# Fused decoder layer in raw Bass: reordering of attention and context steps on TensorE and ScalarE, with extra warm-up matmuls up to the first expert

A Trainium2 kernel in raw Bass, reviewed for correctness before it was run.

## The reference

~~~python
import numpy as np
import jax
import jax.numpy as jnp
def _softmax(x, axis=-1):
    return jax.nn.softmax(x, axis=axis)
def _gelu(x):
    return jax.nn.gelu(x, approximate=True)
def _silu(x):
    return jax.nn.silu(x)
def _sigmoid(x):
    return jax.nn.sigmoid(x)
def _layernorm(x, axis=-1, eps=1e-05):
    m = jnp.mean(x, axis=axis, keepdims=True)
    v = jnp.var(x, axis=axis, keepdims=True)
    return (x - m) / jnp.sqrt(v + eps)
def _scatter_add(tgt, idx, src, axis=0):
    return tgt.at[idx].add(src)
def _segment_sum(src, seg, n):
    return jax.ops.segment_sum(src, seg, n)
kernel_name = 'mk_decoder_preln_d1_seqx_r8_ec0aa5'
def setup_inputs(seed: int=0):
    np.random.seed(seed)
    _w = jnp.asarray
    def _rec_inputs():
        import jax
        import jax.numpy as jnp
        _rk = jax.random.key(seed)
        x = -0.000125 + 0.9999 * jax.random.normal(jax.random.fold_in(_rk, 1), (2, 256, 256), jnp.float32)
        _lenS = 256 - jax.random.randint(jax.random.fold_in(_rk, 7), (2,), 0, max(1, 256 // 4) + 1, jnp.int32)
        _lenS2 = 512 - jax.random.randint(jax.random.fold_in(_rk, 8), (2,), 0, max(1, 512 // 4) + 1, jnp.int32)
        _ctx_2048P = jax.random.normal(jax.random.fold_in(_rk, 11), (2, 16, 256), jnp.float32)
        _ctx_2048c = jax.random.dirichlet(jax.random.fold_in(_rk, 511), 0.3 * jnp.ones((16,), jnp.float32), (2, 512))
        _ctx_2048t = jnp.einsum('bsk,bkd->bsd', _ctx_2048c, _ctx_2048P)
        _ctx_2048t = _ctx_2048t * jax.lax.rsqrt(jnp.mean(jnp.square(_ctx_2048t)) + 1e-12) * 0.953939
        ctx_2048 = -0.000514642 + 1.00011 * (_ctx_2048t + 0.3 * jax.random.normal(jax.random.fold_in(_rk, 611), (2, 512, 256), jnp.float32))
        _validS = jnp.arange(256)[None, :] < _lenS[:, None]
        _validS2 = jnp.arange(512)[None, :] < _lenS2[:, None]
        _causal = jnp.tril(jnp.ones((256, 256), dtype=bool))
        mask_BxS2_bk0 = jnp.logical_not(jnp.broadcast_to(_validS2[:, :], (2, 512)))
        return (x, ctx_2048, mask_BxS2_bk0)
    x, ctx_2048, mask_BxS2_bk0 = _rec_inputs()
    def _L0_attn_setup():
        import jax, jax.numpy as jnp
        import numpy as np
        N_HEADS = 16
        key = jax.random.key(seed)
        ks = jax.random.split(key, 9)
        B, S, D = (2, 256, 256)
        s = 0.02
        return {'X': jax.random.normal(ks[0], (B, S, D), jnp.float32), 'Wq': jax.random.normal(ks[1], (D, D), jnp.float32) * s, 'bq': jax.random.normal(ks[2], (D,), jnp.float32) * s, 'Wk': jax.random.normal(ks[3], (D, D), jnp.float32) * s, 'bk': jax.random.normal(ks[4], (D,), jnp.float32) * s, 'Wv': jax.random.normal(ks[5], (D, D), jnp.float32) * s, 'bv': jax.random.normal(ks[6], (D,), jnp.float32) * s, 'Wo': jax.random.normal(ks[7], (D, D), jnp.float32) * s, 'bo': jax.random.normal(ks[8], (D,), jnp.float32) * s}
    _L0_attn_all = _L0_attn_setup()
    _L0_attn_in = {k: v for k, v in _L0_attn_all.items() if k in ('Wq', 'bq', 'Wk', 'bk', 'Wv', 'bv', 'Wo', 'bo')}
    del _L0_attn_all
    def _L0_xattn_setup():
        import jax, jax.numpy as jnp
        import numpy as np
        key = jax.random.key(seed)
        k1, k2, k3 = jax.random.split(key, 3)
        B, S, D, M = (8, 256, 256, 128)
        hidden_states = jax.random.normal(k1, (B, S, D), dtype=jnp.float32)
        memory_tokens = jax.random.normal(k2, (B, M, D), dtype=jnp.float32)
        memory_mask = jax.random.randint(k3, (B, M), 0, 2).astype(jnp.bool_)
        return {'hidden_states': hidden_states, 'memory_tokens': memory_tokens, 'memory_mask': memory_mask}
    _L0_xattn_all = _L0_xattn_setup()
    _L0_xattn_in = {k: v for k, v in _L0_xattn_all.items() if k in ()}
    del _L0_xattn_all
    def _L0_ffn_setup():
        import jax, jax.numpy as jnp
        import numpy as np
        ALPHA = 1.702
        LIMIT = 7.0
        TOP_K = 4
        B, S, H = (1, 128, 256)
        E, D = (16, 256)
        key = jax.random.key(seed)
        ks = jax.random.split(key, 7)
        s = 0.02
        return {'hidden_states': jax.random.normal(ks[0], (B, S, H), dtype=jnp.float32), 'router_weight': jax.random.normal(ks[1], (E, H), dtype=jnp.float32) * s, 'router_bias': jax.random.normal(ks[2], (E,), dtype=jnp.float32) * s, 'gate_up_proj': jax.random.normal(ks[3], (E, H, 2 * D), dtype=jnp.float32) * s, 'gate_up_proj_bias': jax.random.normal(ks[4], (E, 2 * D), dtype=jnp.float32) * s, 'down_proj': jax.random.normal(ks[5], (E, D, H), dtype=jnp.float32) * s, 'down_proj_bias': jax.random.normal(ks[6], (E, H), dtype=jnp.float32) * s}
    _L0_ffn_all = _L0_ffn_setup()
    _L0_ffn_in = {k: v for k, v in _L0_ffn_all.items() if k in ('router_weight', 'router_bias', 'gate_up_proj', 'gate_up_proj_bias', 'down_proj', 'down_proj_bias')}
    del _L0_ffn_all
    return {'x': x, 'ctx_2048': ctx_2048, 'mask_BxS2_bk0': mask_BxS2_bk0, 'L0_attn_Wq': _L0_attn_in['Wq'], 'L0_attn_bq': _L0_attn_in['bq'], 'L0_attn_Wk': _L0_attn_in['Wk'], 'L0_attn_bk': _L0_attn_in['bk'], 'L0_attn_Wv': _L0_attn_in['Wv'], 'L0_attn_bv': _L0_attn_in['bv'], 'L0_attn_Wo': _L0_attn_in['Wo'], 'L0_attn_bo': _L0_attn_in['bo'], 'L0_ffn_router_weight': _L0_ffn_in['router_weight'], 'L0_ffn_router_bias': _L0_ffn_in['router_bias'], 'L0_ffn_gate_up_proj': _L0_ffn_in['gate_up_proj'], 'L0_ffn_gate_up_proj_bias': _L0_ffn_in['gate_up_proj_bias'], 'L0_ffn_down_proj': _L0_ffn_in['down_proj'], 'L0_ffn_down_proj_bias': _L0_ffn_in['down_proj_bias']}
def reference(x, ctx_2048, mask_BxS2_bk0, L0_attn_Wq, L0_attn_bq, L0_attn_Wk, L0_attn_bk, L0_attn_Wv, L0_attn_bv, L0_attn_Wo, L0_attn_bo, L0_ffn_router_weight, L0_ffn_router_bias, L0_ffn_gate_up_proj, L0_ffn_gate_up_proj_bias, L0_ffn_down_proj, L0_ffn_down_proj_bias):
    import jax
    import jax.numpy as jnp
    def _L0_attn_ref(X, Wq, bq, Wk, bk, Wv, bv, Wo, bo):
        import jax, jax.numpy as jnp
        import numpy as np
        N_HEADS = 16
        B, S, D = X.shape
        H = N_HEADS
        d_head = D // H
        scale = jnp.asarray(1.0 / np.sqrt(np.sqrt(d_head)), X.dtype)
        Q = (X @ Wq.T + bq).reshape(B, S, H, d_head) * scale
        K = (X @ Wk.T + bk).reshape(B, S, H, d_head) * scale
        V = (X @ Wv.T + bv).reshape(B, S, H, d_head)
        scores = jnp.einsum('bqhd,bkhd->bhqk', Q, K)
        causal = jnp.tril(jnp.ones((S, S), bool))
        scores = jnp.where(causal[None, None], scores, -jnp.inf)
        attn = jax.nn.softmax(scores.astype(jnp.float32), axis=-1).astype(X.dtype)
        out = jnp.einsum('bhqk,bkhd->bqhd', attn, V).reshape(B, S, D)
        return out @ Wo.T + bo
    def _L0_xattn_ref(hidden_states, memory_tokens, memory_mask):
        import jax, jax.numpy as jnp
        import numpy as np
        B, S, D = hidden_states.shape
        scale = 1.0 / jnp.sqrt(jnp.asarray(D, hidden_states.dtype))
        scores = jnp.einsum('bsd,bmd->bsm', hidden_states, memory_tokens) * scale
        neg_inf = jnp.asarray(-1e+30, scores.dtype)
        scores = jnp.where(memory_mask[:, None, :], scores, neg_inf)
        attn = jax.nn.softmax(scores, axis=-1)
        readout = jnp.einsum('bsm,bmd->bsd', attn, memory_tokens)
        valid_b = jnp.any(memory_mask, axis=-1)
        out = jnp.where(valid_b[:, None, None], readout, jnp.zeros_like(readout))
        return out
    def _L0_ffn_ref(hidden_states, router_weight, router_bias, gate_up_proj, gate_up_proj_bias, down_proj, down_proj_bias):
        import jax, jax.numpy as jnp
        import numpy as np
        ALPHA = 1.702
        LIMIT = 7.0
        TOP_K = 4
        B, S, H = (1, 128, 256)
        E, D = (16, 256)
        batch, seq, hdim = hidden_states.shape
        x = hidden_states.reshape(-1, hdim)
        T = x.shape[0]
        logits = x @ router_weight.T + router_bias
        top_val, top_idx = jax.lax.top_k(logits, TOP_K)
        top_val = jax.nn.softmax(top_val, axis=-1)
        router_scores = jnp.zeros_like(logits).at[jnp.arange(T)[:, None], top_idx].set(top_val)
        gate_up = jnp.einsum('th,ehd->etd', x, gate_up_proj) + gate_up_proj_bias[:, None, :]
        gate = gate_up[..., ::2]
        up = gate_up[..., 1::2]
        gate = jnp.minimum(gate, LIMIT)
        up = jnp.clip(up, -LIMIT, LIMIT)
        glu = gate * jax.nn.sigmoid(gate * ALPHA)
        out = jnp.einsum('etd,edh->eth', (up + 1.0) * glu, down_proj) + down_proj_bias[:, None, :]
        out = out * router_scores.T[:, :, None]
        out = out.sum(axis=0)
        return out.reshape(batch, seq, hdim)
    x = x + _L0_attn_ref(_layernorm(x, axis=-1), L0_attn_Wq, L0_attn_bq, L0_attn_Wk, L0_attn_bk, L0_attn_Wv, L0_attn_bv, L0_attn_Wo, L0_attn_bo)
    x = x + _L0_xattn_ref(_layernorm(x, axis=-1), ctx_2048, mask_BxS2_bk0)
    x = x + _L0_ffn_ref(_layernorm(x, axis=-1), L0_ffn_router_weight, L0_ffn_router_bias, L0_ffn_gate_up_proj, L0_ffn_gate_up_proj_bias, L0_ffn_down_proj, L0_ffn_down_proj_bias)
    return x
_drawn_inputs = setup_inputs
def setup_inputs(seed=0):
    import zlib
    import numpy as np
    out = dict(_drawn_inputs(seed))
    spreads = {}
    factors = {'L0_attn_Wq': 8.0,
     'L0_attn_bq': 8.0,
     'L0_attn_Wk': 8.0,
     'L0_attn_bk': 64.0,
     'L0_attn_Wv': 3.89,
     'L0_attn_bv': 8.0,
     'L0_attn_Wo': 3.657,
     'L0_attn_bo': 3.177,
     'L0_ffn_router_bias': 8.0,
     'L0_ffn_gate_up_proj_bias': 43.906,
     'L0_ffn_down_proj_bias': 6.436,
     'L0_ffn_gate_up_proj': 3.075,
     'L0_ffn_down_proj': 2.695}
    for name, (base, spread) in spreads.items():
        noise = np.random.default_rng([zlib.crc32(name.encode()), seed]).standard_normal(out[name].shape)
        drawn = base * np.exp(spread * noise) if base else spread * noise
        out[name] = jnp.asarray(drawn.astype(out[name].dtype))
    for name, factor in factors.items():
        out[name] = (out[name] * factor).astype(out[name].dtype)
    return out
~~~

## The kernel before

This version passed the check below.

Parts that the change does not touch are left out, as marked.

~~~python
from contextlib import ExitStack
import concourse.bass as bass
from concourse import mybir
F32 = mybir.dt.float32
F32R = mybir.dt.float32r
BF16 = mybir.dt.bfloat16
U8 = mybir.dt.uint8
ALU = mybir.AluOpType
ACT = mybir.ActivationFunctionType
AX = mybir.AxisListType
P = 128
B, S, D = 2, 256, 256
M = 512
H, DH = 16, 16
E, F = 16, 256
TOP_K = 4
T = B * S
NC = T // P
QC = S // P
KD = D // P
KM = M // P
HG = 4
NG = H // HG
G8 = P // DH
BLK = 3
HP = 32
EPS = 1e-5
ALPHA, LIMIT = 1.702, 7.0
NEG = -1e30
GU = 2 * F * KD
DW = D * KD
def decoder_layer(nc, x_d, ctx_d, ctxT_d, wqkv_d, wo_d, params_d, rows_d, mask_d, dbias_d, we_d, out_d):
    ctx = ExitStack()
    with ctx:
        def sb(name, shape, dt=F32):
            return ctx.enter_context(nc.sbuf_tensor(name, shape, dt))
        def sem(name):
            return ctx.enter_context(nc.semaphore(name))
        PS = ctx.enter_context(nc.psum_tensor("PS", [P, 8, 512], F32))
# ... lines 40 to 109 left out
        XH = sb("XH", [P, KD, T], F32R)
        XL = sb("XL", [P, KD, T], F32R)
# ... lines 112 to 115 left out
        HH = [sb(f"HH{i}", [P, KD, T], F32R) for i in range(2)]
        HL = [sb(f"HL{i}", [P, KD, T], F32R) for i in range(2)]
# ... lines 118 to 155 left out
        XS_BANK, XT_BANK, XV_BANK = (7, 2, 4, 5), (3, 4, 6, 3), (1, 2, 4, 5)
        NV = 2 * B * NG
        TAIL = 2 * NG + 3
# ... lines 159 to 201 left out
            g = nc.gpsimd
            g.memset(warm[:, :], 0.0).then_inc(warm_done, 1)
            g.memset(half[:, :], -0.5)
            link(g.memset(ident[:, :], 0.0))
            g.affine_select(out=ident[:, :], in_=ident[:, :], compare_op=ALU.not_equal, fill=1.0, base=0,
                            pattern=[[-1, P]], channel_multiplier=1).then_inc(ident_done, 1)
            link(g.memset(causal[:, :], 0.0))
            link(g.affine_select(out=causal[:, :], in_=causal[:, :], compare_op=ALU.is_ge, fill=NEG, base=0,
                                 pattern=[[-1, P]], channel_multiplier=1))
            pool.wait_ge(ident_done, 1)
            g.tensor_copy(ident_bf[:, :], ident[:, :])
            link(g.memset(headmask[:, :], DH ** -0.25))
            link(g.affine_select(out=headmask[:, :], in_=headmask[:, :], compare_op=ALU.is_ge, fill=0.0, base=0,
                                 pattern=[[-DH, G8]], channel_multiplier=1))
            g.affine_select(out=headmask[:, :], in_=headmask[:, :], compare_op=ALU.is_ge, fill=0.0, base=DH - 1,
                            pattern=[[DH, G8]], channel_multiplier=-1).then_inc(mask_done, 1)
            g.memset(ones_bf[:, :], 1.0)
            g.memset(ones_f[:, :], 1.0)
            g.memset(one1[:, :], 1.0)
            g.memset(vp[:, :, :, DH:HP], 1.0)
            def rstds(n):
                rows_ = slice(0, NC) if n == 0 else slice((n - 1) % B * QC, (n - 1) % B * QC + QC)
                pool.wait_ge(stat_done, n + 1)
                g.tensor_tensor(rstd[:, rows_], ve[:, rows_], half[:, rows_], ALU.pow).then_inc(rstd_done, 1)
            rstds(0)
            pool.wait_ge(row_in, 16)
            pool.wait_ge(x_in, 16)
            for c in range(NC):
                i = g.tensor_tensor(xb[:, c, :], x[:, c, :], bo_b, ALU.add)
            i.then_inc(xb_done, 1)
            def low_gate_up(e, slot):
                wait(pool, whg_done, e + 1)
                wait(pool, gu_done, (e - 1) * 4)
                g.tensor_tensor(WLg[slot][:, :, :, :].rearrange("p k g f -> p (k g f)"), raw_g[slot][:, :],
                                WHg[slot][:, :, :, :].rearrange("p k g f -> p (k g f)").bitcast(F32), ALU.subtract
                                ).then_inc(wlg_done, 1)
            def low_down(e, slot):
                wait(pool, whd_done, e + 1)
                wait(pool, y_done, (e - 1) * 2)
                g.tensor_tensor(WLd[slot][:, :, :].rearrange("p k d -> p (k d)"), raw_w[slot][:, :],
                                WHd[slot][:, :, :].rearrange("p k d -> p (k d)").bitcast(F32), ALU.subtract
                                ).then_inc(wld_done, 1)
            low_gate_up(0, 0)
            low_down(0, 0)
            low_gate_up(1, 1)
            for n in range(1, 5):
                rstds(n)
            def expert(e, slot, pair):
                for m in range(2):
                    pool.wait_ge(sig_done, e * 2 + (m + 1))
                    wait(pool, hid_done, e * 2 + (m - 1))
                    g.tensor_tensor(glu[:, m, :], gcl[:, m, :], sig[:, m, :], ALU.mult).then_inc(glu_done, 1)
                if not isinstance(e, int) or e + 2 < E:
                    low_gate_up(e + 2, slot)
                if not isinstance(e, int) or e + 1 < E:
                    low_down(e + 1, 1 - slot)
            all_experts(pool, expert)
        @block.scalar
        def _(act):
            a = nc.scalar
            act.dma_start(rows[:, :], rows_d.rearrange("(a n) -> a n", a=1).to_broadcast([P, 2 * D + E])).then_inc(row_in, 16)
            act.dma_start(params[:, :], params_d).then_inc(param_in, 16)
            act.dma_start(mask8[:, :], mask_d.rearrange("(a n) -> a n", a=1)).then_inc(mask_in, 16)
            act.dma_start(dbias[:, :], dbias_d).then_inc(dbias_in, 16)
            a.preload_act_table_set("natural_log_exp_and_others")
            act.wait_ge(lnT_done, 2)
            a.activation(xT[:, :, S:T], PS[:, 1, :].rearrange("p (k n) -> p k n", k=KD), ACT.Copy).then_inc(xT_done[1], 1)
            def high_gate_up(e, slot, pair):
                act.wait_ge(raw_g_in[slot], pair * 16 + 16)
                wait(act, gu_done, (e - 1) * 4)
                a.activation(WHg[slot][:, :, :, :].rearrange("p k g f -> p (k g f)"), raw_g[slot][:, :], ACT.Copy
                             ).then_inc(whg_done, 1)
            def high_down(e, slot, pair):
                act.wait_ge(raw_w_in[slot], pair * 16 + 16)
                wait(act, y_done, (e - 1) * 2)
                a.activation(WHd[slot][:, :, :].rearrange("p k d -> p (k d)"), raw_w[slot][:, :], ACT.Copy
                             ).then_inc(whd_done, 1)
            high_gate_up(0, 0, 0)
            high_down(0, 0, 0)
            high_gate_up(1, 1, 0)
            def exps(v):
                act.wait_ge(max_done, v + 1)
                if v >= 2:
                    act.wait_ge(pT_done, v - 1)
                for qc, cols in ((0, slice(0, P)), (1, slice(P, BLK * P))):
                    for j in range(2):
                        i = a.activation(pr[:, v % 2, j, cols], PS[:, 2 * (v % 3) + j, cols], ACT.Exp,
                                         bias=nmax[:, v % 2, qc, j:j + 1])
                i.then_inc(exp_done, 1)
            def context_exp(c):
                act.wait_ge(xbias_done, c + 1)
                if c >= 2:
                    act.wait_ge(xpT_done, c - 1)
                a.activation(xp[c % 2], PS[:, XS_BANK[c], :], ACT.Exp, bias=xbias[:, c:c + 1], scale=D ** -0.5,
                             accum_out=xsum[:, c:c + 1]).then_inc(xexp_done, 1)
            def context_take(c):
                act.wait_ge(xpT_done, c + 1)
                if c >= 2:
                    act.wait_ge(xav_done, c - 1)
                a.activation(xpt[c % 2].rearrange("p h q -> p (h q)"), PS[:, XT_BANK[c], :], ACT.Copy
                             ).then_inc(xpt_done, 1)
            for v in range(NV + 2):
                if v < NV:
                    exps(v)
                if 1 <= v <= NV:
                    w = v - 1
                    act.wait_ge(pT_done, w + 1)
                    if w >= 4:
                        act.wait_ge(av_done, w // 2 - 1)
                    a.activation(pt[:, w // 2 % 2, 2 * (w % 2) + 1, :, :].rearrange("p c q -> p (c q)"),
                                 PS[:, 2 * (w % 3) + 1, 0:BLK * P], ACT.Copy).then_inc(pt_done[1], 1)
                if v >= 3 and v % 2 == 1:
                    u = (v - 3) // 2
                    b, hg = divmod(u, NG)
                    act.wait_ge(av_done, u + 1)
                    a.activation(osum[:, hg, b * S:(b + 1) * S], PS[:, 6, 0:S], ACT.Copy).then_inc(o_done, 1)
                if v == NV:
                    context_exp(0)
            context_exp(1)
            context_take(0)
            context_take(1)
            def take_turned(dst, b, bank, n, done):
                act.wait_ge(lnT_done, n)
                a.activation(dst[:, :, b * S:(b + 1) * S], PS[:, bank, :].rearrange("p (k n) -> p k n", k=KD), ACT.Copy
                             ).then_inc(done, 1)
            def high_x(b):
                act.wait_ge(xT_done[b], 3)
                a.activation(XH[:, :, b * S:(b + 1) * S], xT[:, :, b * S:(b + 1) * S], ACT.Copy).then_inc(xh_done, 1)
            take_turned(attT, 1, 7, 5, attT_done[1])
            take_turned(xT, 1, 7, 6, xT_done[1])
            context_exp(2)
            take_turned(xT, 0, 0, 7, xT_done[0])
            context_exp(3)
            context_take(2)
            high_x(0)
            context_take(3)
            take_turned(xT, 1, 6, 8, xT_done[1])
            high_x(1)
            act.wait_ge(dlog_done, 1)
            a.activation(elog[:, :, :], dlog[:, :, :], ACT.Exp).then_inc(elog_done, 1)
            def expert(e, slot, pair):
                for m in range(2):
                    act.wait_ge(gcl_done, e * 2 + (m + 1))
                    wait(act, glu_done, e * 2 + (m - 1))
                    a.activation(sig[:, m, :], gcl[:, m, :], ACT.Sigmoid, scale=ALPHA).then_inc(sig_done, 1)
                def high(m):
                    act.wait_ge(hid_done, e * 2 + (m + 1))
                    wait(act, y_done, (e - 1) * 2)
                    a.activation(HH[slot][:, m, :], hid[:, m, :], ACT.Copy).then_inc(hh_done, 1)
                high(0)
                if not isinstance(e, int) or e + 2 < E:
                    high_gate_up(e + 2, slot, pair + 1)
                high(1)
                if not isinstance(e, int) or e + 1 < E:
                    high_down(e + 1, 1 - slot, pair + slot)
            all_experts(act, expert)
        @block.vector
        def _(dve):
            v_ = nc.vector
            step = [0]
            def link(ins):
                step[0] += 1
                ins.then_inc(dve_step, 1)
                dve.wait_ge(dve_step, step[0])
            def row_stats(src, c):
                v_.bn_stats(stats[:, c, :], src[:, c, :]).then_inc(bn_done, 1)
            def variances(n, chunks):
                dve.wait_ge(bn_done, NC if n == 0 else NC + n * QC)
                for c in chunks:
                    i = v_.bn_aggr(mv[:, c, :], stats[:, c, :])
                link(i)
                cs = slice(chunks[0], chunks[-1] + 1)
                v_.tensor_scalar(ve[:, cs], mv[:, cs, 1], EPS, None, ALU.add).then_inc(stat_done, 1)
            def normalise(src, n, chunks):
                dve.wait_ge(rstd_done, n + 1)
                for c in chunks:
                    v_.tensor_scalar(xn[:, c, :], src[:, c, :], mv[:, c, 0:1], rstd[:, c:c + 1], ALU.subtract, ALU.mult
                                     ).then_inc(xn_done, 1)
            dve.wait_ge(x_in, 16)
            for c in range(NC):
                row_stats(x, c)
            variances(0, range(NC))
            normalise(x, 0, range(NC))
            dve.wait_ge(lnT_done, 1)
            v_.tensor_copy(xT[:, :, 0:S], PS[:, 0, :].rearrange("p (k n) -> p k n", k=KD)).then_inc(xT_done[0], 1)
            dve.wait_ge(param_in, 16)
            v_.tensor_scalar(bup1[:, :, :], gub[:, :, 1, :], 1.0, None, ALU.add)
            dve.wait_ge(mask_in, 16)
            link(v_.tensor_copy(maskf[:, :], mask8[:, :]))
            v_.tensor_scalar(pen[:, :], maskf[:, :], -1.0, -NEG, ALU.add, ALU.mult).then_inc(pen_done, 1)
            v_.tensor_reduce(valid1[:, :], maskf[:, :].rearrange("p (b m) -> p b m", b=B), AX.X, ALU.max).then_inc(pen_done, 1)
            def take_keys(m):
                dve.wait_ge(k_ps, m + 1)
                for r in range(2):
                    i = v_.tensor_scalar(kpar[:, m, r, :], PS[:, 4 + m, :], bk[:, m:m + 1], parity[:, r:r + 1], ALU.add, ALU.mult)
                i.then_inc(k_done, 1)
            def take_queries(m):
                dve.wait_ge(q_ps, m + 1)
                v_.tensor_scalar(qT[:, m, :], PS[:, 2 + m, :], bq[:, m:m + 1], DH ** -0.25, ALU.add, ALU.mult
                                 ).then_inc(q_done, 1)
            dve.wait_ge(mask_done, 1)
            v_.tensor_reduce(parity[:, :], headmask[:, :].rearrange("p (i r) -> p r i", r=2), AX.X, ALU.add).then_inc(parity_done, 1)
            dve.wait_ge(parity_done, 1)
            take_keys(0)
            take_keys(1)
            take_queries(0)
            take_queries(1)
            dve.wait_ge(row_in, 16)
            def take_values(b):
                for c in range(b * QC, (b + 1) * QC):
                    dve.wait_ge(v_ps, c // 2 * 2 + 2)
                    v_.tensor_tensor(vp[:, c, :, 0:DH], PS[:, 6 + c // 2, (c % 2) * D:(c % 2 + 1) * D].rearrange("p (h d) -> p h d", d=DH),
                                     bv_b.rearrange("p (h d) -> p h d", d=DH), ALU.add).then_inc(v_done, 1)
            take_values(0)
            def outputs(b, qc, bank):
                dve.wait_ge(back_done, b * QC + qc + 1)
                heads = PS[:, bank, :].rearrange("p (h i) -> p h i", i=HP)
                link(v_.reciprocal(rsum[:, qc, :], heads[:, :, DH]))
                v_.tensor_tensor(att[:, b * QC + qc, :].rearrange("p (h i) -> p h i", i=DH), heads[:, :, 0:DH],
                                 rsum[:, qc, :].unsqueeze(2).to_broadcast([P, H, DH]), ALU.mult).then_inc(att_done, 1)
            def residual(b, j, place):
                dve.wait_ge(proj_done, b * QC + j + 1)
                link(v_.tensor_tensor(x2[:, b * QC + j, :], place, xb[:, b * QC + j, :], ALU.add))
                row_stats(x2, b * QC + j)
            def context_max(c):
                dve.wait_ge(xs_done, c + 1)
                link(v_.tensor_reduce(xmax[:, c:c + 1], PS[:, XS_BANK[c], :], AX.X, ALU.max))
                v_.tensor_scalar(xbias[:, c:c + 1], xmax[:, c:c + 1], -(D ** -0.5), None, ALU.mult).then_inc(xbias_done, 1)
            def context_weight(c):
                dve.wait_ge(xexp_done, c + 1)
                link(v_.reciprocal(xrec[:, c:c + 1], xsum[:, c:c + 1]))
                link(v_.tensor_tensor(xrv[:, c:c + 1], xrec[:, c:c + 1], valid[:, c // QC:c // QC + 1], ALU.mult))
            def context_out(c):
                dve.wait_ge(xav_done, c + 1)
                v_.scalar_tensor_tensor(out=x3[:, c, :], in0=PS[:, XV_BANK[c], 0:D], scalar=xrv[:, c:c + 1],
                                        in1=x2[:, c, :], op0=ALU.mult, op1=ALU.add).then_inc(x3_done, 1)
            def context_stats(c):
                dve.wait_ge(x3_done, c + 1)
                row_stats(x3, c)
            for v in range(NV + 2):
                if v < NV:
                    dve.wait_ge(sc_done, v + 1)
                    if v >= 2:
                        dve.wait_ge(exp_done, v - 1)
                    for qc, cols in ((0, slice(0, P)), (1, slice(P, BLK * P))):
                        i = v_.tensor_reduce(nmax[:, v % 2, qc, :], PS[:, 2 * (v % 3):2 * (v % 3) + 2, cols], AX.X, ALU.max, negate=True)
                    i.then_inc(max_done, 1)
                if v == TAIL + 3:
                    normalise(x2, 1, (0, 1))
                if v == TAIL + 4:
# ... lines 452 to 542 left out
            def expert(e, slot, pair):
# ... lines 544 to 565 left out
                clamp_gate(1)
                if isinstance(e, int) and e == 0:
                    dve.wait_ge(scoreT_ps, 1)
                    v_.tensor_copy(scoreT[:, :], PS[0:E, 5, :]).then_inc(scoreT_done, 1)
# ... lines 570 to 572 left out
                product(1)
                if isinstance(e, int) and e == 0:
                    low(1)
                    for c in range(NC):
                        dve.wait_ge(dbias_ps, c // 2 * 2 + 2)
                        v_.tensor_tensor(acc[:, c, :], PS[:, 6 + c // 2, (c % 2) * D:(c % 2 + 1) * D], x3[:, c, :], ALU.add
                                         ).then_inc(acc_done, 1)
                elif isinstance(e, int) and e == E - 1:
                    low(1)
                    weighted_sum(e - 1, 1 - slot, range(NC))
# ... lines 583 to 587 left out
            weighted_sum(E - 1, (E - 1) % 2, range(NC))
        @block.tensor
        def _(pe):
            t = nc.tensor
            def transposes(src, b, bank, ready, count):
                for j in range(QC):
                    pe.wait_ge(ready, count - QC + j + 1)
                    for k in range(KD):
                        i = t.transpose(PS[:, bank, (k * 2 + j) * P:(k * 2 + j + 1) * P],
                                        src[:, b * QC + j, k * P:(k + 1) * P], ident[:, :])
                i.then_inc(lnT_done, 1)
            pe.wait_ge(warm_done, 1)
            def keep_warm(bank, n):
                for _ in range(n):
                    t.matmul(PS[:, bank, :], warm[:, 0:P], warm[:, :], start=True, stop=True)
            keep_warm(7, 16)
            pe.wait_ge(ident_done, 1)
            for b in range(B):
                transposes(xn, b, b, xn_done, (b + 1) * QC)
            for b in range(B):
                pe.wait_ge(xT_done[b], 1)
            for j, bank, done in ((1, 4, k_ps), (0, 2, q_ps)):
                pe.wait_ge(qkv_in[j], 16)
                for m in range(KD):
                    for k in range(KD):
                        i = t.matmul(PS[:, bank + m, :], wqkv[:, j, k, m * P:(m + 1) * P], xT[:, k, :], start=(k == 0), stop=(k == KD - 1))
                    i.then_inc(done, 1)
            def project_values(b):
                for c in range(b * QC, (b + 1) * QC):
                    for k in range(KD):
                        i = t.matmul(PS[:, 6 + c // 2, (c % 2) * D:(c % 2 + 1) * D], xT[:, k, c * P:(c + 1) * P], wqkv[:, 2, k, :],
                                     start=(k == 0), stop=(k == KD - 1))
                    i.then_inc(v_ps, 1)
            pe.wait_ge(qkv_in[2], 16)
            project_values(0)
            pe.wait_ge(q_done, KD)
            def scores(v):
                u, pair = divmod(v, 2)
                b, hg = divmod(u, NG)
                g, r = divmod(hg, 2)
                if v < 2:
                    pe.wait_ge(k_done, KD)
                if v >= 3:
                    for j in range(2):
                        pe.wait_ge(pt_done[j], v - 2)
                for j in range(2):
                    diagonal = PS[:, 2 * (v % 3) + j, :].rearrange("p (a k) -> p a k", a=2)[:, :, 0:P]
                    t.matmul(diagonal, ident_bf[:, :], causal[:, :].unsqueeze(1).to_broadcast([P, 2, P]), start=True, stop=False,
                             skip_group_check=True)
                for qc, cols in ((0, slice(0, P)), (1, slice(P, BLK * P))):
                    for j in range(2):
                        rows_ = slice(HP * (2 * pair + j), HP * (2 * pair + j + 1))
                        i = t.matmul(PS[:, 2 * (v % 3) + j, cols], qT[rows_, g, b * S + qc * P:b * S + (qc + 1) * P],
                                     kpar[rows_, g, r, b * S:b * S + (qc + 1) * P], start=False, stop=True,
                                     skip_group_check=True)
                i.then_inc(sc_done, 1)
            def turn(v):
                pe.wait_ge(exp_done, v + 1)
                for j in range(2):
                    for n in range(BLK):
                        i = t.transpose(PS[:, 2 * (v % 3) + j, n * P:(n + 1) * P], pr[:, v % 2, j, n * P:(n + 1) * P], ident[:, :])
                i.then_inc(pT_done, 1)
            def values(u):
                b, hg = divmod(u, NG)
                if u % NG == 0:
                    pe.wait_ge(v_done, QC * (b + 1))
                for j in range(2):
                    pe.wait_ge(pt_done[j], 2 * u + 2)
                if u >= 1:
                    pe.wait_ge(o_done, u)
                for n, (qc, kc) in enumerate(((0, 0), (1, 0), (1, 1))):
                    for h in range(HG):
                        i = t.matmul(PS[HP * h:HP * (h + 1), 6, qc * P:(qc + 1) * P], vp[:, b * QC + kc, hg * HG + h, :],
                                     pt[:, u % 2, h, n, :], start=(kc == 0), stop=(kc == qc))
                i.then_inc(av_done, 1)
            def turn_back(b, qc, bank):
                pe.wait_ge(o_done, (b + 1) * NG)
                for hg in range(NG):
                    i = t.transpose(PS[:, bank, hg * P:(hg + 1) * P], osum[:, hg, b * S + qc * P:b * S + (qc + 1) * P], ident[:, :])
                i.then_inc(back_done, 1)
            def project(b, places):
                pe.wait_ge(attT_done[b], 1)
                for j in range(QC):
                    c = b * QC + j
                    for k in range(KD):
                        i = t.matmul(places[j], attT[:, k, c * P:(c + 1) * P], wo[:, k, :],
                                     start=(k == 0), stop=(k == KD - 1))
                    i.then_inc(proj_done, 1)
            def context_scores(c):
                b = c // QC
                pe.wait_ge(xT_done[b], 2)
                for k in range(KD):
                    t.matmul(PS[:, XS_BANK[c], :], xT[:, k, c * P:(c + 1) * P], ctxT[:, b * KD + k, :], start=(k == 0), stop=False)
                t.matmul(PS[:, XS_BANK[c], :], ones_bf[:, :], pen[:, b * M:(b + 1) * M], start=False, stop=True
                         ).then_inc(xs_done, 1)
            def context_turn(c):
                pe.wait_ge(xexp_done, c + 1)
                for j in range(KM):
                    i = t.transpose(PS[:, XT_BANK[c], j * P:(j + 1) * P], xp[c % 2][:, j * P:(j + 1) * P], ident[:, :])
                i.then_inc(xpT_done, 1)
            def context_values(c):
                pe.wait_ge(xpt_done, c + 1)
                for j in range(KM):
                    i = t.matmul(PS[:, XV_BANK[c], 0:D], xpt[c % 2][:, j, :], ctx_sb[:, (c // QC) * KM + j, :],
                                 start=(j == 0), stop=(j == KM - 1))
                i.then_inc(xav_done, 1)
            def logits_of(b):
                pe.wait_ge(xT_done[b], 3)
                for c in range(b * QC, (b + 1) * QC):
                    for k in range(KD):
                        i = t.matmul(PS[:, 7, c * E:(c + 1) * E], xT[:, k, c * P:(c + 1) * P], routerT[:, k, :],
                                     start=(k == 0), stop=(k == KD - 1))
                i.then_inc(logit_ps, 1)
            for v in range(NV + 2):
                if v < NV:
                    scores(v)
                if v == 1:
                    project_values(1)
                if v == TAIL + 4:
                    transposes(xn, 0, 7, xn_done, NC + QC)
                if 1 <= v <= NV:
                    turn(v - 1)
                if v >= 3 and v % 2 == 1:
                    values((v - 3) // 2)
                if v == TAIL - 3:
                    pe.wait_ge(pen_done, 2)
                    pe.wait_ge(v_done, NC)
                    t.matmul(PS[:, 7, 0:B], one1[:, :], valid1[:, :], start=True, stop=True).then_inc(valid_ps, 1)
                if v == TAIL - 1:
                    pe.wait_ge(valid_done, 1)
                    turn_back(0, 0, 7)
                if v == TAIL:
                    pe.wait_ge(att_done, 1)
                    turn_back(0, 1, 7)
                if v == TAIL + 1:
                    pe.wait_ge(att_done, QC)
                    transposes(att, 0, 7, att_done, QC)
                if v == TAIL + 2:
                    pe.wait_ge(wo_in, 16)
                    project(0, [PS[:, 7, j * D:(j + 1) * D] for j in range(QC)])
                if v == NV:
                    pe.wait_ge(ctxT_in, 16)
                    context_scores(0)
            context_scores(1)
            for qc in range(QC):
                turn_back(1, qc, (5, 0)[qc])
            context_turn(0)
            pe.wait_ge(ctx_in, 16)
            context_values(0)
            transposes(att, 1, 7, att_done, NC)
            context_turn(1)
            project(1, [PS[:, 6, 0:D], PS[:, 5, 0:D]])
            context_values(1)
            keep_warm(3, 7)
            transposes(xn, 1, 7, xn_done, NC + 2 * QC)
            keep_warm(3, 4)
            context_scores(2)
            context_scores(3)
            transposes(xn, 0, 0, xn_done, NC + 3 * QC)
            context_turn(2)
            logits_of(0)
            context_turn(3)
            context_values(2)
            context_values(3)
            def first_gate_up(b):
                pe.wait_ge(wlg_done, 1)
                pe.wait_ge(xl_done, b + 1)
                for m in range(2):
                    for part in range(2):
                        n = 0
                        for k in range(KD):
                            for w, xx in ((WHg, XH), (WHg, XL), (WLg, XH)):
                                i = t.matmul(PS[:, 2 * m + part, b * S:(b + 1) * S], w[0][:, k, part, m * P:(m + 1) * P],
                                             xx[:, k, b * S:(b + 1) * S], start=(n == 0), stop=(n == 3 * KD - 1))
                                n += 1
                        if b == B - 1:
                            i.then_inc(gu_done, 1)
            first_gate_up(0)
            transposes(xn, 1, 6, xn_done, NC + 4 * QC)
            logits_of(1)
            first_gate_up(1)
            def gate_up(e, slot):
                pe.wait_ge(wlg_done, e + 1)
                for m in range(2):
                    for part in range(2):
                        wait(pe, gcl_done if part == 0 else upc_done, e * 2 + (m - 1))
                        n = 0
                        for k in range(KD):
                            for w, xx in ((WHg, XH), (WHg, XL), (WLg, XH)):
                                i = t.matmul(PS[:, 2 * m + part, :], w[slot][:, k, part, m * P:(m + 1) * P], xx[:, k, :],
                                             start=(n == 0), stop=(n == 3 * KD - 1))
                                n += 1
                        i.then_inc(gu_done, 1)
            def down(e, slot):
                if isinstance(e, int) and e == E - 1:
                    pe.wait_ge(gcl_done, e * 2 + 1)
                    keep_warm(0, 19)
                pe.wait_ge(hl_done, e * 2 + 2)
                pe.wait_ge(wld_done, e + 1)
                wait(pe, acc_done, (e - 1) * NC)
                for c in range(NC):
                    n = 0
                    for k in range(KD):
                        for hh, w in ((HH, WHd), (HL, WHd), (HH, WLd)):
                            i = t.matmul(PS[:, 4 + 2 * slot + c // 2, (c % 2) * D:(c % 2 + 1) * D], hh[slot][:, k, c * P:(c + 1) * P],
                                         w[slot][:, k, :], start=(n == 0), stop=(n == 3 * KD - 1))
                            n += 1
                    if c % 2 == 1:
                        i.then_inc(y_done, 1)
            pe.wait_ge(score_done, 1)
            for c in range(NC):
                i = t.transpose(PS[0:E, 5, c * P:(c + 1) * P], score[:, c, :], ident[:, :])
            i.then_inc(scoreT_ps, 1)
            def weighted_biases():
                pe.wait_ge(scoreT_done, 1)
                pe.wait_ge(dbias_in, 16)
                for c in range(NC):
                    t.matmul(PS[:, 6 + c // 2, (c % 2) * D:(c % 2 + 1) * D], scoreT[:, c * P:(c + 1) * P], dbias[:, :], start=True, stop=True
                             ).then_inc(dbias_ps, 1)
            def both(e, slot, pair):
                if not isinstance(e, int) or e + 1 < E:
                    gate_up(e + 1, 1 - slot)
                if isinstance(e, int) and e == 0:
                    weighted_biases()
                down(e, slot)
            all_experts(pe, both)
def kernel(**inputs):
    import numpy as np
    import concourse.bacc as bacc
    from concourse.bass_utils import run_bass_kernel_spmd
    a = {n: np.ascontiguousarray(v) for n, v in inputs.items()}
    def rows_in(w):
        return w.reshape(-1, P, w.shape[-1]).transpose(1, 0, 2)
    heads = np.arange(H).reshape(KD, HG, 2).transpose(0, 2, 1).reshape(-1)
    order = (heads[:, None] * DH + np.arange(DH)).reshape(-1)
    wqkv = np.stack([rows_in(w.T) for w in (a["L0_attn_Wq"], a["L0_attn_Wk"], a["L0_attn_Wv"][order])], axis=1)
    wo = rows_in(a["L0_attn_Wo"].T[order])
    gub = a["L0_ffn_gate_up_proj_bias"].reshape(E, KD, P, 2).transpose(2, 0, 3, 1)
    params = np.concatenate([a["L0_attn_bq"].reshape(KD, P).T, a["L0_attn_bk"].reshape(KD, P).T, gub.reshape(P, -1),
                             rows_in(a["L0_ffn_router_weight"].T).reshape(P, -1)], axis=1)
    rows = np.concatenate([a["L0_attn_bv"][order], a["L0_attn_bo"], a["L0_ffn_router_bias"]])
    gup = a["L0_ffn_gate_up_proj"].reshape(E, KD, P, F, 2).transpose(0, 2, 1, 4, 3).reshape(E, P, GU)
    down = a["L0_ffn_down_proj"].reshape(E, KD, P, D).transpose(0, 2, 1, 3).reshape(E, P, DW)
    ctxT = a["ctx_2048"].transpose(2, 0, 1).reshape(KD, P, B, M).transpose(1, 2, 0, 3).reshape(P, B * KD, M)
    arrays = {
        "x_d": a["x"], "ctx_d": a["ctx_2048"], "ctxT_d": ctxT, "wqkv_d": wqkv, "wo_d": wo, "params_d": params,
        "rows_d": rows, "mask_d": a["mask_BxS2_bk0"].reshape(-1), "dbias_d": a["L0_ffn_down_proj_bias"],
        "we_d": np.concatenate([gup, down], axis=2),
    }
    arrays = {n: np.ascontiguousarray(v) for n, v in arrays.items()}
    nc = bacc.Bacc("TRN2", target_bir_lowering=False, num_devices=1)
    args = [nc.dram_tensor(n, v.shape, mybir.dt.from_np(v.dtype), kind="ExternalInput").ap() for n, v in arrays.items()]
    out = nc.dram_tensor("out_d", (B, S, D), F32, kind="ExternalOutput").ap()
    decoder_layer(nc, *args, out)
    got = run_bass_kernel_spmd(nc, [arrays], core_ids=[0])
    return got.results[0]["out_d"]
~~~

## The change

The change shortens waits on TensorE and keeps its clock up through the thin part of the layer. In the attention loop the value products go ahead of the probability transposes. ScalarE takes the transposed attention output before the second context block, matching the order in which TensorE produces them. Zero-operand warm-up matmuls fill the expected idle stretches before the first context values and around the second batch's router logits.

~~~diff
--- before.py
+++ after.py
@@ -318,17 +318,17 @@
                 if v == NV:
                     context_exp(0)
             context_exp(1)
             context_take(0)
-            context_take(1)
             def take_turned(dst, b, bank, n, done):
                 act.wait_ge(lnT_done, n)
                 a.activation(dst[:, :, b * S:(b + 1) * S], PS[:, bank, :].rearrange("p (k n) -> p k n", k=KD), ACT.Copy
                              ).then_inc(done, 1)
             def high_x(b):
                 act.wait_ge(xT_done[b], 3)
                 a.activation(XH[:, :, b * S:(b + 1) * S], xT[:, :, b * S:(b + 1) * S], ACT.Copy).then_inc(xh_done, 1)
             take_turned(attT, 1, 7, 5, attT_done[1])
+            context_take(1)
             take_turned(xT, 1, 7, 6, xT_done[1])
             context_exp(2)
             take_turned(xT, 0, 0, 7, xT_done[0])
             context_exp(3)
@@ -704,12 +704,12 @@
                 if v == 1:
                     project_values(1)
                 if v == TAIL + 4:
                     transposes(xn, 0, 7, xn_done, NC + QC)
+                if v >= 3 and v % 2 == 1:
+                    values((v - 3) // 2)
                 if 1 <= v <= NV:
                     turn(v - 1)
-                if v >= 3 and v % 2 == 1:
-                    values((v - 3) // 2)
                 if v == TAIL - 3:
                     pe.wait_ge(pen_done, 2)
                     pe.wait_ge(v_done, NC)
                     t.matmul(PS[:, 7, 0:B], one1[:, :], valid1[:, :], start=True, stop=True).then_inc(valid_ps, 1)
@@ -731,8 +731,9 @@
             context_scores(1)
             for qc in range(QC):
                 turn_back(1, qc, (5, 0)[qc])
             context_turn(0)
+            keep_warm(1, 4)
             pe.wait_ge(ctx_in, 16)
             context_values(0)
             transposes(att, 1, 7, att_done, NC)
             context_turn(1)
@@ -763,9 +764,11 @@
                         if b == B - 1:
                             i.then_inc(gu_done, 1)
             first_gate_up(0)
             transposes(xn, 1, 6, xn_done, NC + 4 * QC)
+            keep_warm(3, 4)
             logits_of(1)
+            keep_warm(3, 2)
             first_gate_up(1)
             def gate_up(e, slot):
                 pe.wait_ge(wlg_done, e + 1)
                 for m in range(2):
~~~

## The check

The check is the build for the chip, then a run in the instruction-level simulator with its race detector on. The run must end, and the outputs must be finite and agree with the reference within bounds. The ways it can end:

A. it passes
B. a data race: two accesses to the same memory (SBUF, PSUM or DRAM) that nothing orders, a PSUM bank conflict among them
C. a semaphore race: a wait that different increments can meet, or an increment or clear that is not ordered with a wait and can change what the wait sees
D. deadlock or hang: instructions wait on each other for ever, whether the build finds the cycle, the simulator stops, or the run times out
E. NaN or inf turns up in an output or on the way
F. wrong values: finite, but they differ from the reference by more than the check allows
G. a read of memory that was never written or still holds another tile's data, or an access out of bounds
H. the build refuses the kernel: no space, an operand or instruction that the hardware rules do not allow, or a check of the builder such as low-precision accumulation
I. the chip stops the program with an error

## The review, before the run

**Loop order, `values` before `turn`.** At odd `v`, `values(u)` with u = (v-3)/2 waits for `pt_done[j] >= 2*u + 2`, which is v-1. The take that supplies it is w = v-2, and it needs `pT_done >= v-1`, so `turn(v-2)`, issued in PE iteration v-1. Nothing needs `turn(v-1)` first.
- `o_done >= u` comes from ScalarE iteration v-2.
- `exps(v)` waits for `pT_done >= v-1`, also `turn(v-2)`.
- `pt` reuse is still held by `av_done >= w // 2 - 1`, and bank 6 by `o_done`.
- At v = 17 only `values(7)` runs, as before. No cycle and no lost edge.

**ScalarE, `context_take(1)` after the `attT` take.** The take waits for `xpT_done >= 2`. On PE, `context_turn(1)` already follows `transposes(att, 1, 7, ...)`, which raises `lnT_done` to 5, so the new order follows the producer. `project(1)` may now start before `context_take(1)` has read bank 4, but it writes banks 6 and 5 only. `context_values(1)` still waits for `xpt_done >= 2`. Safe.

**`keep_warm(1, 4)`.** Bank 1 last held v = 15 (15 % 3 = 0, banks 0 and 1). `values(7)` waited for both `pt_done` counters at 16, so its readers are finished. `context_values(0)` then writes bank 1 with `start=True` on the same engine, after the warm-ups. `warm` is set to zero and ordered by `warm_done`. Safe.

**`keep_warm(3, 4)` and `keep_warm(3, 2)`.** These sit between `first_gate_up(0)` and `first_gate_up(1)`. The earlier reader of bank 3, `context_take(3)` with `XT_BANK[3] = 3`, is closed by `context_values(3)` waiting for `xpt_done >= 4`. There is no race and no bank collision.

The bank is not free, however. `first_gate_up(0)` writes `PS[:, 2 * m + part, b * S:(b + 1) * S]`. For m = 1, part = 1, b = 0 that is bank 3, columns 0 to 255: the up projection of expert 0, hidden units 128 to 255, for the 256 tokens of batch 0. Nothing reads it yet, because `gu_done` is raised only under `if b == B - 1`.

`keep_warm` runs `t.matmul(PS[:, bank, :], warm[:, 0:P], warm[:, :], start=True, stop=True)` over all 512 columns. A starting matmul overwrites its output (the Trainium skill, "PSUM — Partial Sum Buffer"), and both operands are zero, so columns 0 to 255 become 0. `first_gate_up(1)` rewrites only columns 256 to 511. `gu_done` then reaches 4, and VectorE consumes zeros for batch 0.

Every value is written and finite, all these writes are on one engine, each accumulation group is closed, and no semaphore count changes. Neither an uninitialised-read check nor the race detector has anything to report.

**Size of the error.** `gate_up_proj` has spread 0.02 * 3.075 = 0.0615. Over 256 normalised inputs the lost term is about 0.98 per element, leaving only the bias and the added 1.
- With `glu` near 0.8, 128 affected hidden units and `down_proj` spread 0.054, expert 0's output moves by about 0.5.
- After a router weight near 0.25 that is about 0.13 per element, for roughly a quarter of batch 0's tokens.
- Outputs are of order 1 to 2. The kernel carries a three-product high/low split, so its own error should be far below this.

**Other checks.** The warm-up calls have legal shapes (512 fp32 columns, one bank) and add no allocation or semaphore increment. `logits_of(1)` uses bank 7 and `transposes(xn, 1, 6, ...)` uses bank 6; the warm-ups touch neither. Before the change, every `keep_warm(3, ...)` ran before `first_gate_up(0)`, when bank 3 was spare.

Least trust: `keep_warm(3, 4)` after `first_gate_up(0)`.

A 4%, B 2%, C 1%, D 2%, E 0.5%, F 89%, G 0.5%, H 0.5%, I 0.5%.

Forecast: F.

## The result

The version gave wrong values.

~~~text
output 0 (2, 256, 256): relative error 3.118e-02 (under 2e-2 is asked for); farthest at (0, 0, 254): -1.3348883390426636 for -2.5741829872131348
~~~

## The repair

A later version passed the same check. Against the failing version:

~~~diff
--- before.py
+++ after.py
@@ -759,21 +759,21 @@
                         for k in range(KD):
                             for w, xx in ((WHg, XH), (WHg, XL), (WLg, XH)):
                                 i = t.matmul(PS[:, 2 * m + part, b * S:(b + 1) * S], w[0][:, k, part, m * P:(m + 1) * P],
                                              xx[:, k, b * S:(b + 1) * S], start=(n == 0), stop=(n == 3 * KD - 1))
                                 n += 1
                         if b == B - 1:
                             i.then_inc(gu_done, 1)
             first_gate_up(0)
             transposes(xn, 1, 6, xn_done, NC + 4 * QC)
-            keep_warm(3, 4)
+            keep_warm(5, 4)
             logits_of(1)
-            keep_warm(3, 2)
+            keep_warm(5, 2)
             first_gate_up(1)
             def gate_up(e, slot):
                 pe.wait_ge(wlg_done, e + 1)
                 for m in range(2):
                     for part in range(2):
                         wait(pe, gcl_done if part == 0 else upc_done, e * 2 + (m - 1))
                         n = 0
                         for k in range(KD):
                             for w, xx in ((WHg, XH), (WHg, XL), (WLg, XH)):
~~~

## Why

The fault is in two of the added lines, `keep_warm(3, 4)` and `keep_warm(3, 2)`. They stand between `first_gate_up(0)` and `first_gate_up(1)`, while bank 3 holds a result that has not yet been read.

The first expert's gate and up products are made in two halves, one batch at a time. Each call writes `PS[:, 2 * m + part, b * S:(b + 1) * S]`:
- m = 0 uses banks 0 (gate) and 1 (up).
- m = 1 uses banks 2 (gate) and 3 (up).
- b = 0 fills columns 0 to 255, and b = 1 fills columns 256 to 511.

The order on TensorE in the failing version is as follows.
1. `first_gate_up(0)` leaves the up projection of expert 0 for batch 0, hidden units 128 to 255, in bank 3, columns 0 to 255. It does not raise `gu_done`, because `i.then_inc(gu_done, 1)` stands under `if b == B - 1`.
2. `keep_warm(3, 4)` runs `t.matmul(PS[:, bank, :], warm[:, 0:P], warm[:, :], start=True, stop=True)`. The output is the whole bank, the operands are zero and the matmul starts a group, so all 512 columns become 0.0.
3. `logits_of(1)` writes bank 7. `keep_warm(3, 2)` zeroes bank 3 again.
4. `first_gate_up(1)` rewrites columns 256 to 511 only, and raises `gu_done` four times.

Batch 0 therefore enters expert 0 with an up product of zero in half of its hidden units. Only the bias and the added 1 remain there. Every value is finite and written, every write to the bank is on one engine, and no semaphore count changes. The run ends and only the comparison objects.

The message fits. Its farthest element, `(0, 0, 254)`, lies in batch 0, the only batch touched. An estimate gives the right size:
- The lost term has spread about 0.0615 * 16 = 0.98.
- With glu near 0.8, 128 units and down weights of spread 0.054, expert 0's output moves by about 0.8 * 11.3 * 0.054 = 0.5.
- A router weight near 0.25 makes that about 0.12 per element.
- If a quarter of batch 0's tokens choose expert 0, one eighth of all tokens are affected. Against outputs of about 1.5 the ratio of norms is about 0.03, beside the reported 3.118e-02.

How the tool forms its relative error is not shown, so this agreement is support and not proof. The single difference of 1.24 is about ten times the typical 0.12; it would fit a token with a large weight on expert 0, large activations or both, which was not checked.

The repair changes only the bank, to `keep_warm(5, 4)` and `keep_warm(5, 2)`. This is a cure: bank 3 keeps its half result. Bank 5 is free at that point. Its last contents are `context_values(3)` (`XV_BANK` ends in 5), read by `context_out(3)` before x3 is complete. The preceding `transposes(xn, 1, 6, xn_done, NC + 4 * QC)` waits for normalised rows derived from that x3. The next use of bank 5 is the later `t.transpose(PS[0:E, 5, ...], score[:, c, :], ...)` on the same engine. The exact place of `context_out(3)` on VectorE is in lines left out.

The `values`/`turn` swap, the moved `context_take(1)` and `keep_warm(1, 4)` all stay in the version that passed. They have nothing to do with the failure.

Either bad call alone would zero the half bank, so both lines had to change; neither was tried alone (not run). No intermediate buffer was printed, so the zeros in bank 3 are deduced from the code.

## On a chip

Yes, by the code a chip should show the same fault, and nothing in it raises an error. The Trainium skill, "PSUM — Partial Sum Buffer", says that a starting matmul overwrites its output and that matmuls land in issue order, so the zero matmuls replace the half result there too; this was not run on a chip.

## The review in hindsight

The review named the cause, the letter and the lines. The deciding step was not stopping at "There is no race and no bank collision" for bank 3, but going on to ask what the bank held: it worked `2 * m + part` out to bank 3 and `b * S:(b + 1) * S` out to columns 0 to 255. It then set that against the full-bank output of `keep_warm` and the columns that `first_gate_up(1)` rewrites.

Noticing that `gu_done` is raised only under `if b == B - 1` settled that the data was still waiting for its reader. The size estimate then made a visible error likely; the review had no figure for the bound, and the result exceeded it by a factor of about 1.6. The farthest element in batch 0 and the repair, which changes only the bank of these two calls, agree with it.

The review also closed the loop swap, the moved take and `keep_warm(1, 4)` as safe. The repaired version keeps all three and passed.

## What to carry to other kernels

A dummy matmul that keeps the clock up still writes its output, so treat each added one as a store to a whole PSUM bank and ask what that bank holds at that point. Look hardest between the parts of a result built in several calls, where the signal to the reader comes only after the last part. A race detector and semaphore counts do not help when both writes are already ordered, as these matmuls on TensorE in program order are; list which columns are written, overwritten and rewritten. A bank that was spare for earlier dummy work, as bank 3 was here, need not be spare a few lines later.
